# Start-up load order, vector-engine step order and the drain steps of the pipelined graph-attention layer

A Trainium2 kernel in raw Bass, reviewed for correctness before it was run.

## The reference

~~~python
import numpy as np
import jax
import jax.numpy as jnp
def _softmax(x, axis=-1):
    return jax.nn.softmax(x, axis=axis)
def _gelu(x):
    return jax.nn.gelu(x, approximate=True)
def _silu(x):
    return jax.nn.silu(x)
def _sigmoid(x):
    return jax.nn.sigmoid(x)
def _layernorm(x, axis=-1, eps=1e-05):
    m = jnp.mean(x, axis=axis, keepdims=True)
    v = jnp.var(x, axis=axis, keepdims=True)
    return (x - m) / jnp.sqrt(v + eps)
def _scatter_add(tgt, idx, src, axis=0):
    return tgt.at[idx].add(src)
def _segment_sum(src, seg, n):
    return jax.ops.segment_sum(src, seg, n)
kernel_name = 'mk_adj_resnorm_d1_adj_r2_b193d0'
def setup_inputs(seed: int=0):
    np.random.seed(seed)
    _w = jnp.asarray
    def _rec_inputs():
        import jax
        import jax.numpy as jnp
        _gk = jax.random.key(seed)
        x = 7.22e-05 + 1 * jax.random.normal(jax.random.fold_in(_gk, 1), (128, 64, 512), jnp.float32)
        _w = (1.0 + jnp.arange(64, dtype=jnp.float32)) ** (-0.5)
        _w = _w / _w.mean()
        _pij = jnp.clip(0.125 * _w[:, None] * _w[None, :], 0.0, 1.0)
        _a = jax.random.uniform(jax.random.fold_in(_gk, 2), (128, 64, 64)) < _pij
        _a = jnp.logical_or(_a, jnp.eye(64, dtype=bool))
        adj = _a.astype(jnp.int32)
        return (x, adj)
    x, adj = _rec_inputs()
    def _L0_gnn_setup():
        import jax, jax.numpy as jnp
        import numpy as np
        import math
        D_MODEL = 512
        N_HEADS = 16
        D_HEAD = D_MODEL // N_HEADS
        B, S = (4, 1024)
        key = jax.random.key(seed)
        ks = jax.random.split(key, 10)
        x = jax.random.normal(ks[0], (B, S, D_MODEL), dtype=jnp.float32)
        mask = jax.random.randint(ks[1], (B, S, S), 0, 2, dtype=jnp.int32)
        eye = jnp.eye(S, dtype=jnp.int32)[None]
        mask = jnp.maximum(mask, eye)
        std = 1.0 / math.sqrt(D_MODEL)
        Wq = jax.random.normal(ks[2], (D_MODEL, D_MODEL), dtype=jnp.float32) * std
        Wk = jax.random.normal(ks[3], (D_MODEL, D_MODEL), dtype=jnp.float32) * std
        Wv = jax.random.normal(ks[4], (D_MODEL, D_MODEL), dtype=jnp.float32) * std
        Wo = jax.random.normal(ks[5], (D_MODEL, D_MODEL), dtype=jnp.float32) * std
        bq = jnp.zeros((D_MODEL,), dtype=jnp.float32)
        bk = jnp.zeros((D_MODEL,), dtype=jnp.float32)
        bv = jnp.zeros((D_MODEL,), dtype=jnp.float32)
        bo = jnp.zeros((D_MODEL,), dtype=jnp.float32)
        return {'x': x, 'mask': mask, 'Wq': Wq, 'bq': bq, 'Wk': Wk, 'bk': bk, 'Wv': Wv, 'bv': bv, 'Wo': Wo, 'bo': bo}
    _L0_gnn_all = _L0_gnn_setup()
    _L0_gnn_in = {k: v for k, v in _L0_gnn_all.items() if k in ('Wq', 'bq', 'Wk', 'bk', 'Wv', 'bv', 'Wo', 'bo')}
    del _L0_gnn_all
    return {'x': x, 'adj': adj, 'L0_gnn_Wq': _L0_gnn_in['Wq'], 'L0_gnn_bq': _L0_gnn_in['bq'], 'L0_gnn_Wk': _L0_gnn_in['Wk'], 'L0_gnn_bk': _L0_gnn_in['bk'], 'L0_gnn_Wv': _L0_gnn_in['Wv'], 'L0_gnn_bv': _L0_gnn_in['bv'], 'L0_gnn_Wo': _L0_gnn_in['Wo'], 'L0_gnn_bo': _L0_gnn_in['bo']}
def reference(x, adj, L0_gnn_Wq, L0_gnn_bq, L0_gnn_Wk, L0_gnn_bk, L0_gnn_Wv, L0_gnn_bv, L0_gnn_Wo, L0_gnn_bo):
    import jax
    import jax.numpy as jnp
    def _L0_gnn_ref(x, mask, Wq, bq, Wk, bk, Wv, bv, Wo, bo):
        import jax, jax.numpy as jnp
        import numpy as np
        import math
        D_MODEL = 512
        N_HEADS = 16
        D_HEAD = D_MODEL // N_HEADS
        B, S = (4, 1024)
        b, s, _ = x.shape
        scale = 1.0 / math.sqrt(D_HEAD)
        def heads(t):
            return t.reshape(b, s, N_HEADS, D_HEAD).transpose(0, 2, 1, 3)
        q = heads(x @ Wq + bq)
        k = heads(x @ Wk + bk)
        v = heads(x @ Wv + bv)
        scores = jnp.einsum('bhqd,bhkd->bhqk', q, k) * scale
        scores = jnp.where(mask[:, None] == 0, -jnp.inf, scores)
        attn = jax.nn.softmax(scores, axis=-1)
        out = jnp.einsum('bhqk,bhkd->bhqd', attn, v)
        out = out.transpose(0, 2, 1, 3).reshape(b, s, D_MODEL)
        return out @ Wo + bo
    x = _layernorm(x + _L0_gnn_ref(x, adj, L0_gnn_Wq, L0_gnn_bq, L0_gnn_Wk, L0_gnn_bk, L0_gnn_Wv, L0_gnn_bv, L0_gnn_Wo, L0_gnn_bo), axis=-1)
    return x
_drawn_inputs = setup_inputs
def setup_inputs(seed=0):
    import zlib
    import numpy as np
    out = dict(_drawn_inputs(seed))
    spreads = {'L0_gnn_bq': (0.0, 0.1),
     'L0_gnn_bk': (0.0, 0.1),
     'L0_gnn_bv': (0.0, 0.1),
     'L0_gnn_bo': (0.0, 0.1)}
    factors = {}
    for name, (base, spread) in spreads.items():
        noise = np.random.default_rng([zlib.crc32(name.encode()), seed]).standard_normal(out[name].shape)
        drawn = base * np.exp(spread * noise) if base else spread * noise
        out[name] = jnp.asarray(drawn.astype(out[name].dtype))
    for name, factor in factors.items():
        out[name] = (out[name] * factor).astype(out[name].dtype)
    return out
~~~

## The kernel before

This version passed the check below.

~~~python
import concourse.bass as bass
from concourse import mybir
from contextlib import ExitStack
def graph_attention_layernorm(nc, xT, x, adj, Wq, bq, Wk, bk, Wv, bv, Wo, bo, out):
    F32 = mybir.dt.float32
    F32R = mybir.dt.float32r
    I32 = mybir.dt.int32
    ALU = mybir.AluOpType
    ACT = mybir.ActivationFunctionType
    AX = mybir.AxisListType
    BATCHES, NODES, D = x.shape
    HEADS = 16
    DH = D // HEADS
    P = 128
    CH = D // P
    HC = P // DH
    PAIRS = BATCHES // 2
    GP = 4
    GN = GP * P
    SCALE = float(DH) ** -0.5
    NEG = -1.0e30
    EPS = 1e-5
    V_LAG, S_LAG, T_LAG, O_LAG = 3, 4, 5, 6
    AHEAD = 4
    STEPS = PAIRS + O_LAG
    TURN = 8
    LOOP_END = PAIRS - TURN
    xT_v = xT.rearrange("(c p) n -> p c n", p=P)
    x_v = x.rearrange("b n d -> (b n) d")
    out_v = out.rearrange("b n d -> (b n) d")
    adj_v = adj.rearrange("(t b) q k -> (b q) t k", b=2)
    ctx = ExitStack()
    with ctx:
        def sb(name, shape, dt=F32):
            return ctx.enter_context(nc.sbuf_tensor(name, shape, dt))
        def pb(name, shape):
            return ctx.enter_context(nc.psum_tensor(name, shape, F32))
        def sem(name):
            return ctx.enter_context(nc.semaphore(name))
        w_hi = {n: sb(f"w{n}_hi", [P, CH, D], F32R) for n in "qkvo"}
        w_lo = {n: sb(f"w{n}_lo", [P, CH, D], F32R) for n in "qkvo"}
        w_stage = sb("w_stage", [P, 2, CH, D])
        x_raw = sb("x_raw", [P, 2, CH, P])
        x_hi = sb("x_hi", [P, 2, CH, GN], F32R)
        x_lo = sb("x_lo", [P, 2, CH, GN], F32R)
        qT = sb("qT", [P, 2, CH, GN])
        kT = sb("kT", [P, 2, CH, GN])
        v_sb = sb("v_sb", [P, 2, D])
        k_diag = sb("k_diag", [P, 2, CH, 2, HC, NODES])
        scores = sb("scores", [P, 2, HEADS, NODES])
        probsT = sb("probsT", [P, HEADS, 2, NODES])
        oT = sb("oT", [P, CH, 2, NODES])
        oT_hi = sb("oT_hi", [P, CH, P], F32R)
        oT_lo = sb("oT_lo", [P, CH, P], F32R)
        resid = sb("resid", [P, 2, D])
        bo_rows = sb("bo_rows", [P, D])
        bq_col = sb("bq_col", [P, CH])
        bk_col = sb("bk_col", [P, CH])
        bv_col = sb("bv_col", [P, CH])
        adj_sb = sb("adj_sb", [P, GP, NODES], I32)
        no_edge = sb("no_edge", [P, GP, NODES])
        row_max = sb("row_max", [P, 2, HEADS])
        row_sum = sb("row_sum", [P, 2, HEADS])
        row_inv = sb("row_inv", [P, 2, HEADS])
        stats = sb("stats", [P, nc.vector.BN_STATS_DIM])
        mean_var = sb("mean_var", [P, 2, 2])
        var_eps = sb("var_eps", [P, 1])
        rstd = sb("rstd", [P, 2])
        minus_half = sb("minus_half", [P, 1])
        ps_v = pb("ps_v", [P, D])
        ps_qk = [pb(f"ps_qk{i}", [P, GN]) for i in range(2)]
        ps_out = pb("ps_out", [P, D])
        ps_scores = pb("ps_scores", [P, HEADS, NODES])
        ps_oT = pb("ps_oT", [P, CH, 2, NODES])
        x_first_in = [sem(f"x_first_in{c}") for c in range(CH)]
        wq_in = [sem(f"wq_in{c}") for c in range(CH)]
        weights_in = {n: sem(f"weights_in_{n}") for n in "kvo"}
        biases_in = sem("biases_in")
        bo_in = sem("bo_in")
        x_raw_in = [sem(f"x_raw_in{i}") for i in range(2)]
        adj_in = sem("adj_in")
        resid_in = [sem(f"resid_in{i}") for i in range(2)]
        stored = [sem(f"stored{i}") for i in range(2)]
        half_ready = sem("half_ready")
        k_diag_zero = sem("k_diag_zero")
        probsT_zero = sem("probsT_zero")
        w_hi_ready = sem("w_hi_ready")
        w_vo_hi_ready = sem("w_vo_hi_ready")
        w_lo_ready = sem("w_lo_ready")
        x_hi_ready = sem("x_hi_ready")
        x_lo_ready = sem("x_lo_ready")
        v_done = sem("v_done")
        v_ready = sem("v_ready")
        qk_done = [sem(f"qk{i}_done") for i in range(2)]
        qk_out = [sem(f"qk{i}_out") for i in range(2)]
        k_diag_ready = sem("k_diag_ready")
        scores_done = sem("scores_done")
        no_edge_ready = sem("no_edge_ready")
        scores_masked = sem("scores_masked")
        max_ready = sem("max_ready")
        shifted = sem("shifted")
        exp_ready = sem("exp_ready")
        sum_ready = sem("sum_ready")
        inv_ready = sem("inv_ready")
        probs_ready = sem("probs_ready")
        probsT_ready = sem("probsT_ready")
        attended = sem("attended")
        oT_ready = sem("oT_ready")
        oT_hi_ready = sem("oT_hi_ready")
        oT_lo_ready = sem("oT_lo_ready")
        projected = sem("projected")
        resid_biased = sem("resid_biased")
        y_ready = sem("y_ready")
        stats_ready = sem("stats_ready")
        mean_var_ready = sem("mean_var_ready")
        var_eps_ready = sem("var_eps_ready")
        rstd_ready = sem("rstd_ready")
        normed = sem("normed")
        waits_passed = {e: sem(f"waits_passed{i}") for i, e in enumerate((nc.gpsimd, nc.vector))}
        block = ctx.enter_context(nc.Block())
        def steps(engine, step):
            for s in range(TURN):
                step(s, s)
            with engine.Fori(1, LOOP_END // TURN) as turn:
                for j in range(TURN):
                    step(turn * TURN + j, TURN + j)
            for s in range(LOOP_END, STEPS):
                step(s, s)
        def has_pair(r, lag):
            return 0 <= r - lag < PAIRS
        def wait(engine, semaphore, value):
            if not isinstance(value, int) or value > 0:
                engine.wait_ge(semaphore, value)
        def wait_apart(engine, semaphore, value):
            wait(engine, semaphore, value)
            if not isinstance(value, int):
                engine.sem_inc(waits_passed[engine], 1)
        def qk_chunk(r, i):
            u = 2 * (r % GP) + i
            return "qk"[u // CH], u % CH
        x_first = scores[:].rearrange("p a h k -> p (a h k)").rearrange("p (c n) -> p c n", n=GN)
        staged = {"q": qT[:, 1], "k": kT[:, 1], "v": w_stage[:, 0], "o": w_stage[:, 1]}
        @block.sync
        def _(sp):
            def load_x(s, r):
                sp.dma_start(x_raw[:, r % 2], xT_v[:, :, bass.ds(s * P, P)]).then_inc(x_raw_in[r % 2], 16)
            for c in range(CH):
                sp.dma_start(x_first[:, c, :], xT_v[:, c, 0:GN]).then_inc(x_first_in[c], 16)
                sp.dma_start(staged["q"][:, c, :], Wq[c * P:(c + 1) * P, :]).then_inc(wq_in[c], 16)
            sp.dma_start(staged["k"], Wk.rearrange("(c p) n -> p c n", p=P)).then_inc(weights_in["k"], 16)
            for n, w in (("v", Wv), ("o", Wo)):
                sp.dma_start(staged[n], w.rearrange("(c p) n -> p c n", p=P)).then_inc(weights_in[n], 16)
            for t in range(AHEAD, AHEAD + 2):
                load_x(t, t)
            sp.dma_start(adj_sb[:], adj_v[:, 0:GP, :]).then_inc(adj_in, 16)
            sp.dma_start(bo_rows[:], bo.partition_broadcast(P)).then_inc(bo_in, 16)
            for i in range(2):
                sp.dma_start(resid[:, i, :], x_v[i * P:(i + 1) * P, :]).then_inc(resid_in[i], 16)
            def step(s, r):
                if r % GP == 0 and has_pair(r, S_LAG) and r < PAIRS:
                    sp.wait_ge(scores_masked, s - S_LAG + 1)
                    sp.dma_start(adj_sb[:], adj_v[:, bass.ds(s, GP), :]).then_inc(adj_in, 16)
                if r + AHEAD + 2 < PAIRS:
                    sp.wait_ge(x_lo_ready, s + AHEAD + 1)
                    load_x(s + AHEAD + 2, r)
                if has_pair(r, O_LAG):
                    par = r % 2
                    sp.wait_ge(normed, s - O_LAG + 1)
                    sp.dma_start(out_v[bass.ds((s - O_LAG) * P, P), :],
                                 resid[:, par, :]).then_inc(stored[par], 16)
                    if has_pair(r + 2, O_LAG):
                        sp.wait_ge(stored[par], (s - O_LAG - par) * 8 + 16)
                        sp.dma_start(resid[:, par, :],
                                     x_v[bass.ds((s - O_LAG + 2) * P, P), :]).then_inc(resid_in[par], 16)
            steps(sp, step)
            for i in range(2):
                sp.wait_ge(stored[i], 16 * (PAIRS // 2))
        @block.gpsimd
        def _(pool):
            with nc.allow_non_contiguous_dma("three biases of 512 values, one per partition and chunk"):
                for col, b in ((bq_col, bq), (bk_col, bk), (bv_col, bv)):
                    pool.dma_start(col[:], b.rearrange("(c p) -> p c", p=P)).then_inc(biases_in, 16)
            nc.gpsimd.memset(minus_half[:], -0.5).then_inc(half_ready, 1)
            for c in range(CH):
                pool.wait_ge(x_hi_ready, c + 1)
                nc.gpsimd.tensor_tensor(x_lo[:, 0, c, :], x_first[:, c, :], x_hi[:, 0, c, :].bitcast(F32),
                                        ALU.subtract).then_inc(x_lo_ready, 1)
            nc.gpsimd.memset(k_diag[:], 0.0).then_inc(k_diag_zero, 1)
            nc.gpsimd.memset(probsT[:], 0.0).then_inc(probsT_zero, 1)
            pool.wait_ge(bo_in, 16)
            pool.wait_ge(half_ready, 1)
            def step(s, r):
                par = r % 2
                if has_pair(r, O_LAG):
                    pool.wait_ge(oT_hi_ready, s - O_LAG + 1)
                    nc.gpsimd.tensor_tensor(oT_lo[:], oT[:].rearrange("p c b q -> p c (b q)"),
                                            oT_hi[:].bitcast(F32), ALU.subtract).then_inc(oT_lo_ready, 1)
                if r + AHEAD < PAIRS:
                    gpar, n = (r // GP + 1) % 2, slice(r % GP * P, (r % GP + 1) * P)
                    pool.wait_ge(x_hi_ready, s + AHEAD + 1)
                    nc.gpsimd.tensor_tensor(x_lo[:, gpar, :, n], x_raw[:, par], x_hi[:, gpar, :, n].bitcast(F32),
                                            ALU.subtract).then_inc(x_lo_ready, 1)
                if has_pair(r, O_LAG):
                    pool.wait_ge(resid_in[par], (s - O_LAG - par) * 8 + 16)
                    nc.gpsimd.tensor_tensor(resid[:, par, :], resid[:, par, :], bo_rows[:],
                                            ALU.add).then_inc(resid_biased, 1)
                if has_pair(r, S_LAG):
                    pool.wait_ge(max_ready, s - S_LAG + 1)
                    nc.gpsimd.tensor_tensor(scores[:, par], scores[:, par],
                                            row_max[:, par, :].unsqueeze(2).to_broadcast([P, HEADS, NODES]),
                                            ALU.subtract).then_inc(shifted, 1)
                if has_pair(r, O_LAG):
                    pool.wait_ge(var_eps_ready, s - O_LAG + 1)
                    nc.gpsimd.tensor_tensor(rstd[:, par:par + 1], var_eps[:], minus_half[:],
                                            ALU.pow).then_inc(rstd_ready, 1)
                if has_pair(r, S_LAG):
                    pool.wait_ge(inv_ready, s - S_LAG + 1)
                    nc.gpsimd.tensor_tensor(scores[:, par], scores[:, par],
                                            row_inv[:, par, :].unsqueeze(2).to_broadcast([P, HEADS, NODES]),
                                            ALU.mult).then_inc(probs_ready, 1)
            steps(pool, step)
        @block.scalar
        def _(act):
            for c in range(CH):
                act.wait_ge(x_first_in[c], 16)
                nc.scalar.copy(x_hi[:, 0, c, :], x_first[:, c, :]).then_inc(x_hi_ready, 1)
                act.wait_ge(wq_in[c], 16)
                nc.scalar.copy(w_hi["q"][:, c, :], staged["q"][:, c, :]).then_inc(w_hi_ready, 1)
            act.wait_ge(biases_in, 48)
            def qk_to_sbuf(s, r, i):
                gpar = (r // GP) % 2
                kind, m = qk_chunk(r, i)
                dst, bias = (qT, bq_col) if kind == "q" else (kT, bk_col)
                act.wait_ge(qk_done[i], s + 1)
                nc.scalar.activation(dst[:, gpar, m, :], ps_qk[i][:], ACT.Identity,
                                     bias=bias[:, m:m + 1]).then_inc(qk_out[i], 1)
            def spread_keys(s, r):
                par, gpar, j = r % 2, ((r - S_LAG) // GP) % 2, r % GP
                if j == 0:
                    act.wait_ge(qk_out[1], s)
                if r == S_LAG:
                    act.wait_ge(k_diag_zero, 1)
                wait(act, scores_done, s - S_LAG - 1)
                for h in range(HC):
                    q = slice(h * DH, (h + 1) * DH)
                    last = nc.scalar.copy(
                        k_diag[q, par, :, :, h, :],
                        kT[q, gpar, :, j * P:(j + 1) * P].rearrange("p c (b k) -> p c b k", b=2))
                last.then_inc(k_diag_ready, 1)
            def step(s, r):
                par = r % 2
                if r == 1:
                    act.wait_ge(weights_in["k"], 16)
                    for c in range(CH):
                        nc.scalar.copy(w_hi["k"][:, c, :], staged["k"][:, c, :]).then_inc(w_hi_ready, 1)
                if has_pair(r, S_LAG):
                    act.wait_ge(v_done, s - S_LAG + 1)
                    wait(act, attended, s - S_LAG - 1)
                    nc.scalar.copy(v_sb[:, par, :], ps_v[:]).then_inc(v_ready, 1)
                if has_pair(r, O_LAG):
                    act.wait_ge(oT_ready, s - O_LAG + 1)
                    nc.scalar.copy(oT_hi[:], oT[:].rearrange("p c b q -> p c (b q)")).then_inc(oT_hi_ready, 1)
                if r + AHEAD < PAIRS:
                    gpar, n = (r // GP + 1) % 2, slice(r % GP * P, (r % GP + 1) * P)
                    act.wait_ge(x_raw_in[par], (s - par) * 8 + 16)
                    nc.scalar.copy(x_hi[:, gpar, :, n], x_raw[:, par]).then_inc(x_hi_ready, 1)
                if has_pair(r + 1, S_LAG) and (r + 1) % GP != 0:
                    spread_keys(s + 1, r + 1)
                if r < PAIRS:
                    qk_to_sbuf(s, r, 0)
                if has_pair(r, S_LAG):
                    act.wait_ge(shifted, s - S_LAG + 1)
                    nc.scalar.activation(scores[:, par], scores[:, par], ACT.Exp, scale=SCALE).then_inc(exp_ready, 1)
                if r < PAIRS:
                    qk_to_sbuf(s, r, 1)
                if has_pair(r + 1, S_LAG) and (r + 1) % GP == 0:
                    spread_keys(s + 1, r + 1)
            steps(act, step)
        @block.vector
        def _(dve):
            for i, n in enumerate("qkvo"):
                if n == "k":
                    dve.wait_ge(weights_in["k"], 16)
                if n in "vo":
                    dve.wait_ge(weights_in[n], 16)
                    for c in range(CH):
                        nc.vector.tensor_copy(w_hi[n][:, c, :], staged[n][:, c, :]).then_inc(w_vo_hi_ready, 1)
                for c in range(CH):
                    if n in "qk":
                        dve.wait_ge(w_hi_ready, CH * i + c + 1)
                    else:
                        dve.wait_ge(w_vo_hi_ready, CH * (i - 2) + c + 1)
                    nc.vector.tensor_tensor(w_lo[n][:, c, :], staged[n][:, c, :], w_hi[n][:, c, :].bitcast(F32),
                                            ALU.subtract).then_inc(w_lo_ready, 1)
            dve.wait_ge(biases_in, 48)
            def step(s, r):
                par = r % 2
                if has_pair(r, O_LAG):
                    dve.wait_ge(attended, s - O_LAG + 1)
                    nc.vector.tensor_tensor(oT[:], ps_oT[:],
                                            bv_col[:].unsqueeze(2).unsqueeze(3).to_broadcast([P, CH, 2, NODES]),
                                            ALU.add).then_inc(oT_ready, 1)
                if has_pair(r, S_LAG):
                    j = r % GP
                    if j == 0:
                        dve.wait_ge(adj_in, (s - S_LAG) * 4 + 16)
                        nc.vector.tensor_scalar(no_edge[:], adj_sb[:], 0, NEG, ALU.is_equal,
                                                ALU.mult).then_inc(no_edge_ready, 1)
                        dve.wait_ge(no_edge_ready, s // GP)
                    dve.wait_ge(scores_done, s - S_LAG + 1)
                    nc.vector.tensor_tensor(scores[:, par], ps_scores[:],
                                            no_edge[:, j:j + 1, :].to_broadcast([P, HEADS, NODES]),
                                            ALU.add).then_inc(scores_masked, 1)
                    dve.wait_ge(scores_masked, s - S_LAG + 1)
                    nc.vector.reduce_max(row_max[:, par, :], scores[:, par], AX.X).then_inc(max_ready, 1)
                if has_pair(r, T_LAG):
                    if r == T_LAG:
                        dve.wait_ge(probsT_zero, 1)
                    dve.wait_ge(probs_ready, s - T_LAG + 1)
                    for b in range(2):
                        for qh in range(2):
                            for kh in range(2):
                                src, dst = b * NODES + qh * DH, b * NODES + kh * DH
                                last = nc.vector.transpose(
                                    probsT[dst:dst + DH, :, b, qh * DH:(qh + 1) * DH],
                                    scores[src:src + DH, 1 - par, :, kh * DH:(kh + 1) * DH])
                    last.then_inc(probsT_ready, 1)
                if has_pair(r, O_LAG):
                    dve.wait_ge(projected, s - O_LAG + 1)
                    dve.wait_ge(resid_biased, s - O_LAG + 1)
                    nc.vector.tensor_tensor(resid[:, par, :], ps_out[:], resid[:, par, :],
                                            ALU.add).then_inc(y_ready, 1)
                    dve.wait_ge(y_ready, s - O_LAG + 1)
                    nc.vector.bn_stats(stats[:], resid[:, par, :]).then_inc(stats_ready, 1)
                    wait_apart(dve, stats_ready, s - O_LAG + 1)
                    nc.vector.bn_aggr(mean_var[:, par, :], stats[:]).then_inc(mean_var_ready, 1)
                    dve.wait_ge(mean_var_ready, s - O_LAG + 1)
                    nc.vector.tensor_scalar(var_eps[:], mean_var[:, par, 1:2], EPS, None,
                                            ALU.add).then_inc(var_eps_ready, 1)
                if has_pair(r, S_LAG):
                    dve.wait_ge(exp_ready, s - S_LAG + 1)
                    nc.vector.reduce_sum(row_sum[:, par, :], scores[:, par], AX.X).then_inc(sum_ready, 1)
                    dve.wait_ge(sum_ready, s - S_LAG + 1)
                    nc.vector.reciprocal(row_inv[:, par, :], row_sum[:, par, :]).then_inc(inv_ready, 1)
                if has_pair(r, O_LAG):
                    dve.wait_ge(rstd_ready, s - O_LAG + 1)
                    nc.vector.tensor_scalar(resid[:, par, :], resid[:, par, :], mean_var[:, par, 0:1],
                                            rstd[:, par:par + 1], ALU.subtract, ALU.mult).then_inc(normed, 1)
            steps(dve, step)
        @block.tensor
        def _(pe):
            def split_matmuls(dst, lhs, rhs, ready=lambda c: None):
                for c in range(CH):
                    ready(c)
                    (l_hi, l_lo), (r_hi, r_lo) = lhs(c), rhs(c)
                    nc.tensor.matmul(dst, l_hi, r_hi, start=(c == 0), stop=False)
                    nc.tensor.matmul(dst, l_hi, r_lo, start=False, stop=False)
                    last = nc.tensor.matmul(dst, l_lo, r_hi, start=False, stop=(c == CH - 1))
                return last
            def project_qk(s, r, i):
                gpar = (r // GP) % 2
                kind, m = qk_chunk(r, i)
                cols = slice(m * P, (m + 1) * P)
                def ready(c):
                    if kind == "q" and r < GP:
                        pe.wait_ge(w_lo_ready, c + 1)
                        pe.wait_ge(x_lo_ready, c + 1)
                    if kind == "k" and r < GP:
                        pe.wait_ge(w_lo_ready, CH + c + 1)
                split_matmuls(ps_qk[i][:], lambda c: (w_hi[kind][:, c, cols], w_lo[kind][:, c, cols]),
                              lambda c: (x_hi[:, gpar, c, :], x_lo[:, gpar, c, :]), ready).then_inc(qk_done[i], 1)
            def step(s, r):
                par = r % 2
                if has_pair(r, S_LAG):
                    gpar, j = ((r - S_LAG) // GP) % 2, r % GP
                    pe.wait_ge(k_diag_ready, s - S_LAG + 1)
                    wait(pe, scores_masked, s - S_LAG)
                    for c in range(CH):
                        for b in range(2):
                            n0 = j * P + b * NODES
                            last = nc.tensor.matmul(
                                ps_scores[b * NODES:(b + 1) * NODES, c * HC:(c + 1) * HC, :],
                                qT[:, gpar, c, n0:n0 + NODES], k_diag[:, par, c, b, :, :], start=True, stop=True)
                    last.then_inc(scores_done, 1)
                def project_out():
                    if r == O_LAG:
                        pe.wait_ge(w_lo_ready, 4 * CH)
                    pe.wait_ge(oT_lo_ready, s - O_LAG + 1)
                    wait(pe, y_ready, s - O_LAG)
                    split_matmuls(ps_out[:], lambda c: (oT_hi[:, c, :], oT_lo[:, c, :]),
                                  lambda c: (w_hi["o"][:, c, :], w_lo["o"][:, c, :])).then_inc(projected, 1)
                for i in range(2):
                    if r < PAIRS:
                        if i == 0 and r and r % GP == 0:
                            pe.wait_ge(x_lo_ready, s + GP)
                        wait(pe, qk_out[i], s)
                        project_qk(s, r, i)
                    if i == 0 and has_pair(r, O_LAG):
                        project_out()
                if has_pair(r, V_LAG):
                    gpar, j = ((r - V_LAG) // GP) % 2, (r - V_LAG) % GP
                    if r == V_LAG:
                        pe.wait_ge(w_lo_ready, 3 * CH)
                    wait(pe, v_ready, s - V_LAG)
                    n = slice(j * P, (j + 1) * P)
                    split_matmuls(ps_v[:], lambda c: (x_hi[:, gpar, c, n], x_lo[:, gpar, c, n]),
                                  lambda c: (w_hi["v"][:, c, :], w_lo["v"][:, c, :])).then_inc(v_done, 1)
                if has_pair(r, T_LAG):
                    pe.wait_ge(probsT_ready, s - T_LAG + 1)
                    pe.wait_ge(v_ready, s - T_LAG + 1)
                    wait(pe, oT_ready, s - T_LAG)
                    for h in range(HEADS):
                        quad, c = h % HC, h // HC
                        last = nc.tensor.matmul(ps_oT[quad * DH:(quad + 1) * DH, c, :, :],
                                                v_sb[:, 1 - par, h * DH:(h + 1) * DH], probsT[:, h, :, :],
                                                start=True, stop=True)
                    last.then_inc(attended, 1)
            steps(pe, step)
_INS = ["x", "adj", "L0_gnn_Wq", "L0_gnn_bq", "L0_gnn_Wk", "L0_gnn_bk",
        "L0_gnn_Wv", "L0_gnn_bv", "L0_gnn_Wo", "L0_gnn_bo"]
def kernel(**inputs):
    import numpy as np
    import concourse.bacc as bacc
    from concourse.bass_utils import run_bass_kernel_spmd
    nc = bacc.Bacc("TRN2", target_bir_lowering=False, num_devices=1)
    x = np.asarray(inputs["x"])
    arrays = {"in_xT": np.ascontiguousarray(x.reshape(-1, x.shape[-1]).T)}
    for name in _INS:
        arrays[f"in_{name}"] = np.ascontiguousarray(inputs[name])
    aps = [nc.dram_tensor(k, a.shape, mybir.dt.from_np(a.dtype), kind="ExternalInput").ap()
           for k, a in arrays.items()]
    out = nc.dram_tensor("out", x.shape, mybir.dt.float32, kind="ExternalOutput").ap()
    graph_attention_layernorm(nc, *aps, out)
    r = run_bass_kernel_spmd(nc, [arrays], core_ids=[0])
    return r.results[0]["out"]
~~~

## The change

The change shortens the fill and drain of a software pipeline over 64 batch pairs. The bias loads move to the sync queue, and the early x tiles are issued ahead of the large weights. In every step the softmax row sum and reciprocal now precede the residual and layernorm work on the vector engine. In the last six steps, where no new pair enters, the scalar engine evacuates the attention output in two halves, so that the low-part subtraction and the output projection can start on the first half, and the tensor engine runs the V projection ahead of the output projection.

~~~diff
--- before.py
+++ after.py
@@ -24,8 +24,9 @@
     AHEAD = 4
     STEPS = PAIRS + O_LAG
     TURN = 8
     LOOP_END = PAIRS - TURN
+    HALVES = ((0, CH // 2), (CH // 2, CH))
     xT_v = xT.rearrange("(c p) n -> p c n", p=P)
     x_v = x.rearrange("b n d -> (b n) d")
     out_v = out.rearrange("b n d -> (b n) d")
     adj_v = adj.rearrange("(t b) q k -> (b q) t k", b=2)
@@ -107,8 +108,11 @@
         attended = sem("attended")
         oT_ready = sem("oT_ready")
         oT_hi_ready = sem("oT_hi_ready")
         oT_lo_ready = sem("oT_lo_ready")
+        oT_part_ready = sem("oT_part_ready")
+        oT_hi_part_ready = sem("oT_hi_part_ready")
+        oT_lo_part_ready = sem("oT_lo_part_ready")
         projected = sem("projected")
         resid_biased = sem("resid_biased")
         y_ready = sem("y_ready")
         stats_ready = sem("stats_ready")
@@ -146,15 +150,18 @@
                 sp.dma_start(x_raw[:, r % 2], xT_v[:, :, bass.ds(s * P, P)]).then_inc(x_raw_in[r % 2], 16)
             for c in range(CH):
                 sp.dma_start(x_first[:, c, :], xT_v[:, c, 0:GN]).then_inc(x_first_in[c], 16)
                 sp.dma_start(staged["q"][:, c, :], Wq[c * P:(c + 1) * P, :]).then_inc(wq_in[c], 16)
+            with nc.allow_non_contiguous_dma("three biases of 512 values, one per partition and chunk"):
+                for col, b in ((bq_col, bq), (bk_col, bk), (bv_col, bv)):
+                    sp.dma_start(col[:], b.rearrange("(c p) -> p c", p=P)).then_inc(biases_in, 16)
+            for t in range(AHEAD, AHEAD + 2):
+                load_x(t, t)
             sp.dma_start(staged["k"], Wk.rearrange("(c p) n -> p c n", p=P)).then_inc(weights_in["k"], 16)
+            sp.dma_start(bo_rows[:], bo.partition_broadcast(P)).then_inc(bo_in, 16)
             for n, w in (("v", Wv), ("o", Wo)):
                 sp.dma_start(staged[n], w.rearrange("(c p) n -> p c n", p=P)).then_inc(weights_in[n], 16)
-            for t in range(AHEAD, AHEAD + 2):
-                load_x(t, t)
             sp.dma_start(adj_sb[:], adj_v[:, 0:GP, :]).then_inc(adj_in, 16)
-            sp.dma_start(bo_rows[:], bo.partition_broadcast(P)).then_inc(bo_in, 16)
             for i in range(2):
                 sp.dma_start(resid[:, i, :], x_v[i * P:(i + 1) * P, :]).then_inc(resid_in[i], 16)
             def step(s, r):
                 if r % GP == 0 and has_pair(r, S_LAG) and r < PAIRS:
@@ -176,11 +183,8 @@
             for i in range(2):
                 sp.wait_ge(stored[i], 16 * (PAIRS // 2))
         @block.gpsimd
         def _(pool):
-            with nc.allow_non_contiguous_dma("three biases of 512 values, one per partition and chunk"):
-                for col, b in ((bq_col, bq), (bk_col, bk), (bv_col, bv)):
-                    pool.dma_start(col[:], b.rearrange("(c p) -> p c", p=P)).then_inc(biases_in, 16)
             nc.gpsimd.memset(minus_half[:], -0.5).then_inc(half_ready, 1)
             for c in range(CH):
                 pool.wait_ge(x_hi_ready, c + 1)
                 nc.gpsimd.tensor_tensor(x_lo[:, 0, c, :], x_first[:, c, :], x_hi[:, 0, c, :].bitcast(F32),
@@ -190,9 +194,15 @@
             pool.wait_ge(bo_in, 16)
             pool.wait_ge(half_ready, 1)
             def step(s, r):
                 par = r % 2
-                if has_pair(r, O_LAG):
+                if r >= PAIRS:
+                    for i, (c0, c1) in enumerate(HALVES):
+                        pool.wait_ge(oT_hi_part_ready, 2 * (s - PAIRS) + i + 1)
+                        nc.gpsimd.tensor_tensor(oT_lo[:, c0:c1], oT[:, c0:c1].rearrange("p c b q -> p c (b q)"),
+                                                oT_hi[:, c0:c1].bitcast(F32),
+                                                ALU.subtract).then_inc(oT_lo_part_ready, 1)
+                elif has_pair(r, O_LAG):
                     pool.wait_ge(oT_hi_ready, s - O_LAG + 1)
                     nc.gpsimd.tensor_tensor(oT_lo[:], oT[:].rearrange("p c b q -> p c (b q)"),
                                             oT_hi[:].bitcast(F32), ALU.subtract).then_inc(oT_lo_ready, 1)
                 if r + AHEAD < PAIRS:
@@ -252,13 +262,22 @@
                 if r == 1:
                     act.wait_ge(weights_in["k"], 16)
                     for c in range(CH):
                         nc.scalar.copy(w_hi["k"][:, c, :], staged["k"][:, c, :]).then_inc(w_hi_ready, 1)
+                if r >= PAIRS:
+                    act.wait_ge(attended, s - O_LAG + 1)
+                    for i, (c0, c1) in enumerate(HALVES):
+                        for c in range(c0, c1):
+                            last = nc.scalar.activation(oT[:, c], ps_oT[:, c], ACT.Identity, bias=bv_col[:, c:c + 1])
+                        last.then_inc(oT_part_ready, 1)
+                        act.wait_ge(oT_part_ready, 2 * (s - PAIRS) + i + 1)
+                        nc.scalar.copy(oT_hi[:, c0:c1], oT[:, c0:c1].rearrange("p c b q -> p c (b q)")
+                                       ).then_inc(oT_hi_part_ready, 1)
                 if has_pair(r, S_LAG):
                     act.wait_ge(v_done, s - S_LAG + 1)
                     wait(act, attended, s - S_LAG - 1)
                     nc.scalar.copy(v_sb[:, par, :], ps_v[:]).then_inc(v_ready, 1)
-                if has_pair(r, O_LAG):
+                if r < PAIRS and has_pair(r, O_LAG):
                     act.wait_ge(oT_ready, s - O_LAG + 1)
                     nc.scalar.copy(oT_hi[:], oT[:].rearrange("p c b q -> p c (b q)")).then_inc(oT_hi_ready, 1)
                 if r + AHEAD < PAIRS:
                     gpar, n = (r // GP + 1) % 2, slice(r % GP * P, (r % GP + 1) * P)
@@ -294,9 +313,9 @@
                                             ALU.subtract).then_inc(w_lo_ready, 1)
             dve.wait_ge(biases_in, 48)
             def step(s, r):
                 par = r % 2
-                if has_pair(r, O_LAG):
+                if r < PAIRS and has_pair(r, O_LAG):
                     dve.wait_ge(attended, s - O_LAG + 1)
                     nc.vector.tensor_tensor(oT[:], ps_oT[:],
                                             bv_col[:].unsqueeze(2).unsqueeze(3).to_broadcast([P, CH, 2, NODES]),
                                             ALU.add).then_inc(oT_ready, 1)
@@ -315,8 +334,10 @@
                     nc.vector.reduce_max(row_max[:, par, :], scores[:, par], AX.X).then_inc(max_ready, 1)
                 if has_pair(r, T_LAG):
                     if r == T_LAG:
                         dve.wait_ge(probsT_zero, 1)
+                    if r >= PAIRS:
+                        dve.wait_ge(attended, s - T_LAG)
                     dve.wait_ge(probs_ready, s - T_LAG + 1)
                     for b in range(2):
                         for qh in range(2):
                             for kh in range(2):
@@ -324,8 +345,13 @@
                                 last = nc.vector.transpose(
                                     probsT[dst:dst + DH, :, b, qh * DH:(qh + 1) * DH],
                                     scores[src:src + DH, 1 - par, :, kh * DH:(kh + 1) * DH])
                     last.then_inc(probsT_ready, 1)
+                if has_pair(r, S_LAG):
+                    dve.wait_ge(exp_ready, s - S_LAG + 1)
+                    nc.vector.reduce_sum(row_sum[:, par, :], scores[:, par], AX.X).then_inc(sum_ready, 1)
+                    dve.wait_ge(sum_ready, s - S_LAG + 1)
+                    nc.vector.reciprocal(row_inv[:, par, :], row_sum[:, par, :]).then_inc(inv_ready, 1)
                 if has_pair(r, O_LAG):
                     dve.wait_ge(projected, s - O_LAG + 1)
                     dve.wait_ge(resid_biased, s - O_LAG + 1)
                     nc.vector.tensor_tensor(resid[:, par, :], ps_out[:], resid[:, par, :],
@@ -336,13 +362,8 @@
                     nc.vector.bn_aggr(mean_var[:, par, :], stats[:]).then_inc(mean_var_ready, 1)
                     dve.wait_ge(mean_var_ready, s - O_LAG + 1)
                     nc.vector.tensor_scalar(var_eps[:], mean_var[:, par, 1:2], EPS, None,
                                             ALU.add).then_inc(var_eps_ready, 1)
-                if has_pair(r, S_LAG):
-                    dve.wait_ge(exp_ready, s - S_LAG + 1)
-                    nc.vector.reduce_sum(row_sum[:, par, :], scores[:, par], AX.X).then_inc(sum_ready, 1)
-                    dve.wait_ge(sum_ready, s - S_LAG + 1)
-                    nc.vector.reciprocal(row_inv[:, par, :], row_sum[:, par, :]).then_inc(inv_ready, 1)
                 if has_pair(r, O_LAG):
                     dve.wait_ge(rstd_ready, s - O_LAG + 1)
                     nc.vector.tensor_scalar(resid[:, par, :], resid[:, par, :], mean_var[:, par, 0:1],
                                             rstd[:, par:par + 1], ALU.subtract, ALU.mult).then_inc(normed, 1)
@@ -382,34 +403,47 @@
                                 ps_scores[b * NODES:(b + 1) * NODES, c * HC:(c + 1) * HC, :],
                                 qT[:, gpar, c, n0:n0 + NODES], k_diag[:, par, c, b, :, :], start=True, stop=True)
                     last.then_inc(scores_done, 1)
                 def project_out():
+                    def ready(c):
+                        if r < PAIRS and c == 0:
+                            pe.wait_ge(oT_lo_ready, s - O_LAG + 1)
+                        if r >= PAIRS and c * 2 % CH == 0:
+                            pe.wait_ge(oT_lo_part_ready, 2 * (s - PAIRS) + c * 2 // CH + 1)
                     if r == O_LAG:
                         pe.wait_ge(w_lo_ready, 4 * CH)
-                    pe.wait_ge(oT_lo_ready, s - O_LAG + 1)
                     wait(pe, y_ready, s - O_LAG)
                     split_matmuls(ps_out[:], lambda c: (oT_hi[:, c, :], oT_lo[:, c, :]),
-                                  lambda c: (w_hi["o"][:, c, :], w_lo["o"][:, c, :])).then_inc(projected, 1)
-                for i in range(2):
-                    if r < PAIRS:
-                        if i == 0 and r and r % GP == 0:
-                            pe.wait_ge(x_lo_ready, s + GP)
-                        wait(pe, qk_out[i], s)
-                        project_qk(s, r, i)
-                    if i == 0 and has_pair(r, O_LAG):
-                        project_out()
-                if has_pair(r, V_LAG):
+                                  lambda c: (w_hi["o"][:, c, :], w_lo["o"][:, c, :]), ready).then_inc(projected, 1)
+                def project_v():
                     gpar, j = ((r - V_LAG) // GP) % 2, (r - V_LAG) % GP
                     if r == V_LAG:
                         pe.wait_ge(w_lo_ready, 3 * CH)
                     wait(pe, v_ready, s - V_LAG)
                     n = slice(j * P, (j + 1) * P)
                     split_matmuls(ps_v[:], lambda c: (x_hi[:, gpar, c, n], x_lo[:, gpar, c, n]),
                                   lambda c: (w_hi["v"][:, c, :], w_lo["v"][:, c, :])).then_inc(v_done, 1)
+                if r < PAIRS:
+                    if r and r % GP == 0:
+                        pe.wait_ge(x_lo_ready, s + GP)
+                    wait(pe, qk_out[0], s)
+                    project_qk(s, r, 0)
+                elif has_pair(r, V_LAG):
+                    project_v()
+                if has_pair(r, O_LAG):
+                    project_out()
+                if r < PAIRS:
+                    wait(pe, qk_out[1], s)
+                    project_qk(s, r, 1)
+                    if has_pair(r, V_LAG):
+                        project_v()
                 if has_pair(r, T_LAG):
                     pe.wait_ge(probsT_ready, s - T_LAG + 1)
                     pe.wait_ge(v_ready, s - T_LAG + 1)
-                    wait(pe, oT_ready, s - T_LAG)
+                    if r < PAIRS:
+                        wait(pe, oT_ready, s - T_LAG)
+                    else:
+                        pe.wait_ge(oT_part_ready, 2 * (s - PAIRS + 1))
                     for h in range(HEADS):
                         quad, c = h % HC, h // HC
                         last = nc.tensor.matmul(ps_oT[quad * DH:(quad + 1) * DH, c, :, :],
                                                 v_sb[:, 1 - par, h * DH:(h + 1) * DH], probsT[:, h, :, :],
~~~

## The check

The check is the build for the chip, then a run in the instruction-level simulator with its race detector on. The run must end, and the outputs must be finite and agree with the reference within bounds. The ways it can end:

A. it passes
B. a data race: two accesses to the same memory (SBUF, PSUM or DRAM) that nothing orders, a PSUM bank conflict among them
C. a semaphore race: a wait that different increments can meet, or an increment or clear that is not ordered with a wait and can change what the wait sees
D. deadlock or hang: instructions wait on each other for ever, whether the build finds the cycle, the simulator stops, or the run times out
E. NaN or inf turns up in an output or on the way
F. wrong values: finite, but they differ from the reference by more than the check allows
G. a read of memory that was never written or still holds another tile's data, or an access out of bounds
H. the build refuses the kernel: no space, an operand or instruction that the hardware rules do not allow, or a check of the builder such as low-precision accumulation
I. the chip stops the program with an error

## The review, before the run

The constants are PAIRS=64, LOOP_END=56 and STEPS=70. The runtime loop uses r=8..15, so every `r >= PAIRS` branch runs only in unrolled steps 64..69 with integer s.

**Place of least trust: handover of `oT` and `ps_oT` at step 64.**
- DVE's last `oT_ready` comes at step 63, making 58. PE at step 63 waits `s - T_LAG` = 58, writes pair 58 and raises `attended` to 59.
- ACT at step 64 waits `attended` ≥ 64-6+1 = 59, so its `ps_oT` read follows both DVE's read and PE's write.
- No wait on the three old semaphores survives past step 63: ACT, Pool, `ready(c)` and the attention block are all guarded by r.

**Counts of the part semaphores.**
- ACT adds two to `oT_part_ready` and two to `oT_hi_part_ready` per step; Pool adds two to `oT_lo_part_ready`.
- Pool waits `2 * (s - PAIRS) + i + 1`. PE waits +1 at c=0 and +2 at c=2, because `c * 2 % CH == 0` holds only there.
- PE overwrites `ps_oT` at step s after `2 * (s - PAIRS + 1)`, which is both of ACT's halves. At the last such step, 68, it needs 10, and steps 64..68 give 10.

**Reuse of `oT`, `oT_hi` and `oT_lo`.** At step s-1 the order is ACT high copy, Pool subtract, PE `project_out` (waiting on both parts), then the attention matmuls that raise `attended`. ACT's first write at step s waits for that count, so all earlier readers are done. Halves in flight together are disjoint in chunks. ACT's own read of `oT` is covered by `act.wait_ge(oT_part_ready, ...)`.

**Ordering lost when DVE's wait on `attended` goes from the tail.**
- `probsT` is rewritten at step s only after PE read pair s-6. The new `dve.wait_ge(attended, s - T_LAG)` is s-5, the same value the old wait had.
- `scores[:, par]` is rewritten after the transposes of step s-1. PE passed `probsT_ready` for them before issuing step s's scores, so `scores_done` carries that order.

**Deadlock from the DVE reorder, in every step.** The row sum waits on exp, exp on `shifted`, and `shifted` on `max_ready`, which DVE raised earlier. Pool issues `shifted` before it waits on `var_eps_ready`, so it does not need DVE's later layernorm part. ACT's preceding `qk_done[0]` wait needs only PE work that depends on DVE step s-1, plus x parts already made. `row_inv` reuse after two steps is ordered through `probs_ready`.

**PE order in the tail.** `project_v` waits `v_ready` = s-3. ACT supplies it at step s after `v_done` and `attended` from PE step s-1, so there is no cycle. For r<64 the order of the matmul groups is unchanged; only two waits before `project_out` swap.

**Start-up.** The three bias DMAs raise `biases_in` to 48, and both consumers wait for 48, the full sum. The strided source stays inside `allow_non_contiguous_dma`; the Trainium skill's DMA page ties only cast and accumulate to the GpSimd queue, so a plain strided load is legal on SP. `x_raw` slots 0 and 1 are fresh. `bo_rows` still has `bo_in`.

**PSUM.** The tensors fill seven banks. ACT's `ps_oT` reads never overlap PE's writes, and `projected` still guards `ps_out` across the mid-group wait.

**Operands.** `oT[:, c]` and `ps_oT[:, c]` are both [128, 2, 64]. The bias is a [P, 1] column. The half slices match as [128, 2, 128].

**Numerics.** An fp32 bias add moves from DVE to ACT Identity, which the kernel already uses for q and k. The high and low split is unchanged.

**Initialisation.** Nothing new is read before it is written.

Chances: A 89%, B 4%, C 2%, D 2%, E 0.5%, F 1%, G 0.5%, H 1%, I 0%.

Forecast: A

## The result

The version passed the check.

## An earlier try

An earlier version of this change failed with a data race:

~~~text
RaceCondition: Single-core race (core 0)
WRITE(probsT) without proper synchronization with prior op READ(probsT) which is PE instruction #4553, but this WRITE is only synchronized with PE instructions through #4552.
Prior Instruction I-4104 :  PE Matmult wait:S[oT_part_ready]>=8 out=[dt.float32@ps_oT_set:[[512, 32], [1, 128]]] in=[dt.float32@probsT_set:[[2048, 128], [1, 128]], dt.float32@v_sb_set:[[1024, 128], [1, 32]]] start_tensor_calc=True stop_tensor_calc=True tile_size=(128, 32) tile_position=(0, 0) 
Current Instruction I-2077 : DVE StreamTranspose wait:S[probs_ready]>=64 out=[dt.float32@probsT_set:[[2048, 32], [128, 16], [1, 32]]] in=[dt.float32@scores_set+1024:[[2048, 32], [64, 16], [1, 32]]] 
~~~

From that version to this one:

~~~diff
--- before.py
+++ after.py
@@ -335,6 +335,8 @@
                 if has_pair(r, T_LAG):
                     if r == T_LAG:
                         dve.wait_ge(probsT_zero, 1)
+                    if r >= PAIRS:
+                        dve.wait_ge(attended, s - T_LAG)
                     dve.wait_ge(probs_ready, s - T_LAG + 1)
                     for b in range(2):
                         for qh in range(2):
~~~

## Which parts matter

Each of these was run through the same check:

- the change without its part at lines 150 to 182 (from `sp.dma_start(staged["k"], Wk.rearrange("(c p) n -> p c n", p=P)).then_`) of the kernel before: passed the check
- the change without its part at lines 328 to 344 (from `if has_pair(r, O_LAG):`) of the kernel before: passed the check
- the change without its part at lines 386 to 411 (from `if r == O_LAG:`) of the kernel before: deadlocked ("DeadlockException: Deadlock detected! / simulate(): machine quiescent with 23 timeline(s) still parked — deadlock: /   core 0 I-1218: parked on SemWait { wait: SyncWait { sync_type: semaphore, id: 145, ant_name: Some("attended"), wait_mode: sem_ge_imm, wait_value: Some(60), wait_reg: None }, receive_overhead_ns: 8 }")

## Why

**The `probsT` rewrite is the place that has actually broken.** In the kernel before, DVE opened each late step with `dve.wait_ge(attended, s - O_LAG + 1)`. The change confines that block to `r < PAIRS`, because ACT now evacuates `ps_oT` in the tail. The same wait had also kept DVE's transposes off `probsT` while PE was still reading it.

The earlier try dropped the wait and put nothing in its place. Its two instructions can be placed by their wait values.
- The PE matmul waits `oT_part_ready` for 8. `2 * (s - PAIRS + 1)` equals 8 at s=67, so it is attention for pair 62.
- The DVE transpose waits `probs_ready` for 64. `s - T_LAG + 1` equals 64 at s=68, so it is for pair 63.

At steps 64 to 67 another path still orders the two. DVE waits `scores_done` for its own step, and PE issues those score matmuls after the attention matmuls of the step before. Step 68 has no score work, because 68 - S_LAG = 64 is not below PAIRS, so that path is gone.

`dve.wait_ge(attended, s - T_LAG)` closes the gap. At step 68 it asks for 63, which PE reaches with the attention of step 67. That work waits for `probsT_ready` 63 from DVE step 67, `v_ready` 63 from ACT step 66 and `oT_part_ready` 8 from ACT step 67. Neither these nor PE's earlier work needs DVE step 68, so the wait can be met. A value one lower would leave PE's latest reads unordered at step 68 (not run).

**The handover to the part semaphores must happen on every engine at once.** Pool raises `oT_lo_ready` only for steps 6 to 63, so it stops at 58. DVE's `oT_ready` stops at 58 as well.

The run that kept PE's old code shows the cost. At step 64 the old `project_out` waits `oT_lo_ready` for 59, a value nobody raises. In PE's order that wait stands before the attention matmuls that would take `attended` to 60. ACT completes step 64 and parks at the top of step 65, where `act.wait_ge(attended, s - O_LAG + 1)` asks for 60, the value in the message. The old `wait(pe, oT_ready, s - T_LAG)` would ask for 59 and could not pass either.

**`ps_oT` and `oT` have ordered owners across step 64.** DVE's last read raises `oT_ready` to 58. PE waits for 58 at step 63 before it writes pair 58, and ACT at step 64 waits `attended` ≥ 59. In the tail PE writes again only after `2 * (s - PAIRS + 1)`, which is both of ACT's halves. PE's `project_out` of the same step comes before those matmuls and waits for Pool's subtraction of both halves, which follows ACT's reads, so the code already gives that order a second time.

ACT rewrites `oT` and `oT_hi` only after `attended`. PE raises that after a `project_out` that waited for Pool's subtraction.

**The two other parts do not carry correctness.** The start-up order of the loads passed in its old form, and so did the old DVE order of row sum after residual. Both new orders pass in the full version. For the row sum, `shifted` is issued by Pool before its wait on `var_eps_ready`, so the chain exp, sum, reciprocal needs nothing from DVE's later work in that step.

**Not settled.** No run tests the halves with other counts, and no run shows whether any part saves time.

## On a chip

The pass says nothing about speed, and the tail's bias add now goes through ScalarE's Identity rather than VectorE; the Trainium skill's ScalarE page lists identity at a 1 ULP table budget, but no chip run is shown. `attended` is raised by the last of the attention matmuls alone, which rests on the statement of the skill's TensorE page that matmuls complete in program order.

## The review in hindsight

The forecast was right. Two steps decided it.

Under the ordering lost on DVE, the review took the new `dve.wait_ge(attended, s - T_LAG)`, worked it out as s-5 and matched it to "the same value the old wait had". That is the line the earlier try lacked.

Its check that "No wait on the three old semaphores survives past step 63" is the property that the deadlocked run violates.

One modest flaw is the ranking. It gave least trust to the `oT` and `ps_oT` handover, while the shown race was in `probsT`. It also did not note that `scores_done` already covers steps 64 to 67, so that the new wait is decisive at step 68 alone.

## What to carry to other kernels

When work moves from one engine to another, list every buffer that the removed wait protected, not only the one the moved instruction touched. Here a wait placed for `ps_oT` was also a guard on `probsT`, and at step 68 the one that counted. Check the last trips of a drain one at a time, because an order that comes indirectly from another stage ends when that stage runs out of work. When a semaphore is replaced from some trip on, find every wait on the old one and compare its value there with the final count.
